# Fusion attention: the layer-norm scaling of the samples moves from the scalar engine to the vector engine, and the statistics hand-off is shortened to match

A Trainium2 kernel in raw Bass, reviewed for correctness before it was run.

## The reference

~~~python
import numpy as np
import jax
import jax.numpy as jnp
def _softmax(x, axis=-1):
    return jax.nn.softmax(x, axis=axis)
def _gelu(x):
    return jax.nn.gelu(x, approximate=True)
def _silu(x):
    return jax.nn.silu(x)
def _sigmoid(x):
    return jax.nn.sigmoid(x)
def _layernorm(x, axis=-1, eps=1e-05):
    m = jnp.mean(x, axis=axis, keepdims=True)
    v = jnp.var(x, axis=axis, keepdims=True)
    return (x - m) / jnp.sqrt(v + eps)
def _scatter_add(tgt, idx, src, axis=0):
    return tgt.at[idx].add(src)
def _segment_sum(src, seg, n):
    return jax.ops.segment_sum(src, seg, n)
kernel_name = 'mk_early_fusion_embed_d1_tok_img256_r4_4e968b'
def setup_inputs(seed: int=0):
    np.random.seed(seed)
    _w = jnp.asarray
    def _rec_inputs():
        import jax
        import jax.numpy as jnp
        _rk = jax.random.key(seed)
        x = -0.00040386 + 0.999972 * jax.random.normal(jax.random.fold_in(_rk, 1), (64, 128, 64, 3), jnp.float32)
        x_txt = jax.random.randint(jax.random.fold_in(_rk, 51), (64, 77), 0, 100, jnp.int32)
        return (x, x_txt)
    x, x_txt = _rec_inputs()
    def _L0_tok_setup():
        import jax, jax.numpy as jnp
        import numpy as np
        B, T, J, LAT = (128, 128, 64, 64)
        EPS = 1e-05
        def layernorm(x, g, b):
            m = jnp.mean(x, axis=-1, keepdims=True)
            v = jnp.var(x, axis=-1, keepdims=True)
            return (x - m) * jax.lax.rsqrt(v + EPS) * g + b
        def conv2d(x, w, b, pad):
            y = jax.lax.conv_general_dilated(x, w, window_strides=(1, 1), padding=pad, dimension_numbers=('NCHW', 'OIHW', 'NCHW'))
            return y + b[None, :, None, None]
        key = jax.random.key(seed)
        ks = jax.random.split(key, 10)
        s = 0.02
        return {'x': jax.random.normal(ks[0], (B, T, J, 3), dtype=jnp.float32), 'ln0_g': jnp.ones((J * 3,), jnp.float32), 'ln0_b': jnp.zeros((J * 3,), jnp.float32), 'ln1_g': jnp.ones((J * 2,), jnp.float32), 'ln1_b': jnp.zeros((J * 2,), jnp.float32), 'conv1_w': jax.random.normal(ks[1], (T, T, 5, 3), jnp.float32) * s, 'conv1_b': jnp.zeros((T,), jnp.float32), 'conv2_w': jax.random.normal(ks[2], (T, T, 5, 2), jnp.float32) * s, 'conv2_b': jnp.zeros((T,), jnp.float32), 'conv3_w': jax.random.normal(ks[3], (2 * T, T, 5, 2), jnp.float32) * s, 'conv3_b': jnp.zeros((2 * T,), jnp.float32), 'out_w': jax.random.normal(ks[4], (2 * J, LAT), jnp.float32) * s, 'out_b': jnp.zeros((LAT,), jnp.float32)}
    _L0_tok_all = _L0_tok_setup()
    _L0_tok_in = {k: v for k, v in _L0_tok_all.items() if k in ('ln0_g', 'ln0_b', 'ln1_g', 'ln1_b', 'conv1_w', 'conv1_b', 'conv2_w', 'conv2_b', 'conv3_w', 'conv3_b', 'out_w', 'out_b')}
    del _L0_tok_all
    def _L0_txt_setup():
        import math
        import jax, jax.numpy as jnp
        import numpy as np
        L, H, D, F, V, S = (4, 8, 64, 256, 100, 512)
        DH = D // H
        EPS = 1e-05
        def positional_encoding(seq_len, d):
            pos = jnp.arange(seq_len, dtype=jnp.float32)[:, None]
            div = jnp.exp(jnp.arange(0, d, 2, dtype=jnp.float32) * (-math.log(10000.0) / d))
            pe = jnp.zeros((seq_len, d), dtype=jnp.float32)
            pe = pe.at[:, 0::2].set(jnp.sin(pos * div))
            pe = pe.at[:, 1::2].set(jnp.cos(pos * div))
            return pe
        def layer_norm(x, g, b):
            mu = jnp.mean(x, axis=-1, keepdims=True)
            var = jnp.mean(jnp.square(x - mu), axis=-1, keepdims=True)
            return (x - mu) * jax.lax.rsqrt(var + EPS) * g + b
        key = jax.random.key(seed)
        ks = jax.random.split(key, 16)
        tokens = jax.random.randint(ks[0], (4, S), 0, V)
        emb = jax.random.normal(ks[1], (V, D), jnp.float32) * 0.02
        emb = emb.at[0].set(0.0)
        def w(k, shape):
            fan = shape[-2] + shape[-1]
            return jax.random.uniform(k, shape, jnp.float32, -1.0, 1.0) * math.sqrt(6.0 / fan)
        return dict(tokens=tokens, emb=emb, Wq=w(ks[2], (L, D, D)), bq=jnp.zeros((L, D)), Wv=w(ks[3], (L, D, D)), bv=jnp.zeros((L, D)), Wo=w(ks[4], (L, D, D)), bo=jnp.zeros((L, D)), W1=w(ks[5], (L, D, F)), b1=jnp.zeros((L, F)), W2=w(ks[6], (L, F, D)), b2=jnp.zeros((L, D)), ln1_g=jnp.ones((L, D)), ln1_b=jnp.zeros((L, D)), ln2_g=jnp.ones((L, D)), ln2_b=jnp.zeros((L, D)), fin_g=jnp.ones((D,)), fin_b=jnp.zeros((D,)))
    _L0_txt_all = _L0_txt_setup()
    _L0_txt_in = {k: v for k, v in _L0_txt_all.items() if k in ('emb', 'Wq', 'bq', 'Wv', 'bv', 'Wo', 'bo', 'W1', 'b1', 'W2', 'b2', 'ln1_g', 'ln1_b', 'ln2_g', 'ln2_b', 'fin_g', 'fin_b')}
    del _L0_txt_all
    def _L0_attn_setup():
        import jax, jax.numpy as jnp
        import numpy as np
        DIM = 64
        HEADS = 4
        HEAD_DIM = DIM // HEADS
        SCALE = HEAD_DIM ** (-0.5)
        key = jax.random.key(seed)
        ks = jax.random.split(key, 9)
        B, N, C = (2, 1024, DIM)
        x = jax.random.normal(ks[0], (B, N, C), dtype=jnp.float32)
        lim = np.sqrt(6.0 / (C + C)).astype(np.float32)
        def w(k):
            return jax.random.uniform(k, (C, C), dtype=jnp.float32, minval=-lim, maxval=lim)
        return {'x': x, 'Wq': w(ks[1]), 'bq': jnp.zeros((C,), jnp.float32), 'Wk': w(ks[2]), 'bk': jnp.zeros((C,), jnp.float32), 'Wv': w(ks[3]), 'bv': jnp.zeros((C,), jnp.float32), 'Wo': w(ks[4]), 'bo': jnp.zeros((C,), jnp.float32)}
    _L0_attn_all = _L0_attn_setup()
    _L0_attn_in = {k: v for k, v in _L0_attn_all.items() if k in ('Wq', 'bq', 'Wk', 'bk', 'Wv', 'bv', 'Wo', 'bo')}
    del _L0_attn_all
    def _L0_ffn_setup():
        import jax, jax.numpy as jnp
        import numpy as np
        C = 64
        HID = 256
        E = 8
        TEMP = 1.0
        key = jax.random.key(seed)
        ks = jax.random.split(key, 7)
        x = jax.random.normal(ks[0], (8, 4096, C), dtype=jnp.float32)
        W1 = jax.random.normal(ks[1], (C, HID), dtype=jnp.float32) * 0.02
        b1 = jnp.zeros((HID,), dtype=jnp.float32)
        Wg = jax.random.normal(ks[2], (HID, E), dtype=jnp.float32) * 0.02
        bg = jnp.zeros((E,), dtype=jnp.float32)
        Wd = jax.random.normal(ks[3], (E, HID, C), dtype=jnp.float32) * 0.02
        bd = jnp.zeros((E, C), dtype=jnp.float32)
        return {'x': x, 'W1': W1, 'b1': b1, 'Wg': Wg, 'bg': bg, 'Wd': Wd, 'bd': bd}
    _L0_ffn_all = _L0_ffn_setup()
    _L0_ffn_in = {k: v for k, v in _L0_ffn_all.items() if k in ('W1', 'b1', 'Wg', 'bg', 'Wd', 'bd')}
    del _L0_ffn_all
    return {'x': x, 'x_txt': x_txt, 'L0_tok_ln0_g': _L0_tok_in['ln0_g'], 'L0_tok_ln0_b': _L0_tok_in['ln0_b'], 'L0_tok_ln1_g': _L0_tok_in['ln1_g'], 'L0_tok_ln1_b': _L0_tok_in['ln1_b'], 'L0_tok_conv1_w': _L0_tok_in['conv1_w'], 'L0_tok_conv1_b': _L0_tok_in['conv1_b'], 'L0_tok_conv2_w': _L0_tok_in['conv2_w'], 'L0_tok_conv2_b': _L0_tok_in['conv2_b'], 'L0_tok_conv3_w': _L0_tok_in['conv3_w'], 'L0_tok_conv3_b': _L0_tok_in['conv3_b'], 'L0_tok_out_w': _L0_tok_in['out_w'], 'L0_tok_out_b': _L0_tok_in['out_b'], 'L0_txt_emb': _L0_txt_in['emb'], 'L0_txt_Wq': _L0_txt_in['Wq'], 'L0_txt_bq': _L0_txt_in['bq'], 'L0_txt_Wv': _L0_txt_in['Wv'], 'L0_txt_bv': _L0_txt_in['bv'], 'L0_txt_Wo': _L0_txt_in['Wo'], 'L0_txt_bo': _L0_txt_in['bo'], 'L0_txt_W1': _L0_txt_in['W1'], 'L0_txt_b1': _L0_txt_in['b1'], 'L0_txt_W2': _L0_txt_in['W2'], 'L0_txt_b2': _L0_txt_in['b2'], 'L0_txt_ln1_g': _L0_txt_in['ln1_g'], 'L0_txt_ln1_b': _L0_txt_in['ln1_b'], 'L0_txt_ln2_g': _L0_txt_in['ln2_g'], 'L0_txt_ln2_b': _L0_txt_in['ln2_b'], 'L0_txt_fin_g': _L0_txt_in['fin_g'], 'L0_txt_fin_b': _L0_txt_in['fin_b'], 'L0_attn_Wq': _L0_attn_in['Wq'], 'L0_attn_bq': _L0_attn_in['bq'], 'L0_attn_Wk': _L0_attn_in['Wk'], 'L0_attn_bk': _L0_attn_in['bk'], 'L0_attn_Wv': _L0_attn_in['Wv'], 'L0_attn_bv': _L0_attn_in['bv'], 'L0_attn_Wo': _L0_attn_in['Wo'], 'L0_attn_bo': _L0_attn_in['bo'], 'L0_ffn_W1': _L0_ffn_in['W1'], 'L0_ffn_b1': _L0_ffn_in['b1'], 'L0_ffn_Wg': _L0_ffn_in['Wg'], 'L0_ffn_bg': _L0_ffn_in['bg'], 'L0_ffn_Wd': _L0_ffn_in['Wd'], 'L0_ffn_bd': _L0_ffn_in['bd']}
def reference(x, x_txt, L0_tok_ln0_g, L0_tok_ln0_b, L0_tok_ln1_g, L0_tok_ln1_b, L0_tok_conv1_w, L0_tok_conv1_b, L0_tok_conv2_w, L0_tok_conv2_b, L0_tok_conv3_w, L0_tok_conv3_b, L0_tok_out_w, L0_tok_out_b, L0_txt_emb, L0_txt_Wq, L0_txt_bq, L0_txt_Wv, L0_txt_bv, L0_txt_Wo, L0_txt_bo, L0_txt_W1, L0_txt_b1, L0_txt_W2, L0_txt_b2, L0_txt_ln1_g, L0_txt_ln1_b, L0_txt_ln2_g, L0_txt_ln2_b, L0_txt_fin_g, L0_txt_fin_b, L0_attn_Wq, L0_attn_bq, L0_attn_Wk, L0_attn_bk, L0_attn_Wv, L0_attn_bv, L0_attn_Wo, L0_attn_bo, L0_ffn_W1, L0_ffn_b1, L0_ffn_Wg, L0_ffn_bg, L0_ffn_Wd, L0_ffn_bd):
    import jax
    import jax.numpy as jnp
    def _L0_tok_ref(x, ln0_g, ln0_b, ln1_g, ln1_b, conv1_w, conv1_b, conv2_w, conv2_b, conv3_w, conv3_b, out_w, out_b):
        import jax, jax.numpy as jnp
        import numpy as np
        B, T, J, LAT = (128, 128, 64, 64)
        EPS = 1e-05
        def layernorm(x, g, b):
            m = jnp.mean(x, axis=-1, keepdims=True)
            v = jnp.var(x, axis=-1, keepdims=True)
            return (x - m) * jax.lax.rsqrt(v + EPS) * g + b
        def conv2d(x, w, b, pad):
            y = jax.lax.conv_general_dilated(x, w, window_strides=(1, 1), padding=pad, dimension_numbers=('NCHW', 'OIHW', 'NCHW'))
            return y + b[None, :, None, None]
        b, t, j, d = x.shape
        h = layernorm(x.reshape(b, t, j * 3), ln0_g, ln0_b).reshape(b, t, j, 3)
        h = jax.nn.relu(conv2d(h, conv1_w, conv1_b, ((2, 2), (1, 1))))
        h = layernorm(h.reshape(b, t, j * 3), ln0_g, ln0_b).reshape(b, t, j, 3)
        h = jax.nn.relu(conv2d(h, conv2_w, conv2_b, ((2, 2), (0, 0))))
        h = layernorm(h.reshape(b, t, j * 2), ln1_g, ln1_b).reshape(b, t, j, 2)
        h = jax.nn.relu(conv2d(h, conv3_w, conv3_b, ((2, 2), (0, 0))))
        h = h.reshape(b, 2 * t, j)
        res = jnp.concatenate([h[:, :t, :], h[:, t:, :]], axis=2)
        res = layernorm(res, ln1_g, ln1_b)
        return res @ out_w + out_b
    def _L0_txt_ref(tokens, emb, Wq, bq, Wv, bv, Wo, bo, W1, b1, W2, b2, ln1_g, ln1_b, ln2_g, ln2_b, fin_g, fin_b):
        import math
        import jax, jax.numpy as jnp
        import numpy as np
        L, H, D, F, V, S = (4, 8, 64, 256, 100, 512)
        DH = D // H
        EPS = 1e-05
        def positional_encoding(seq_len, d):
            pos = jnp.arange(seq_len, dtype=jnp.float32)[:, None]
            div = jnp.exp(jnp.arange(0, d, 2, dtype=jnp.float32) * (-math.log(10000.0) / d))
            pe = jnp.zeros((seq_len, d), dtype=jnp.float32)
            pe = pe.at[:, 0::2].set(jnp.sin(pos * div))
            pe = pe.at[:, 1::2].set(jnp.cos(pos * div))
            return pe
        def layer_norm(x, g, b):
            mu = jnp.mean(x, axis=-1, keepdims=True)
            var = jnp.mean(jnp.square(x - mu), axis=-1, keepdims=True)
            return (x - mu) * jax.lax.rsqrt(var + EPS) * g + b
        B, Sq = tokens.shape
        x = emb[tokens] + positional_encoding(Sq, D)[None]
        scale = 1.0 / math.sqrt(DH)
        for i in range(L):
            q = (x @ Wq[i] + bq[i]).reshape(B, Sq, H, DH).transpose(0, 2, 1, 3)
            k = (x @ Wv[i] + bv[i]).reshape(B, Sq, H, DH).transpose(0, 2, 1, 3)
            v = (x @ Wv[i] + bv[i]).reshape(B, Sq, H, DH).transpose(0, 2, 1, 3)
            scores = jnp.einsum('bhqd,bhkd->bhqk', q, k) * scale
            attn = jax.nn.softmax(scores, axis=-1)
            o = jnp.einsum('bhqk,bhkd->bhqd', attn, v)
            o = o.transpose(0, 2, 1, 3).reshape(B, Sq, D)
            y = o @ Wo[i] + bo[i]
            x = x + layer_norm(y, ln1_g[i], ln1_b[i])
            h = jax.nn.gelu(x @ W1[i] + b1[i], approximate=False)
            y = h @ W2[i] + b2[i]
            x = x + layer_norm(y, ln2_g[i], ln2_b[i])
        return layer_norm(x, fin_g, fin_b)
    def _L0_attn_ref(x, Wq, bq, Wk, bk, Wv, bv, Wo, bo):
        import jax, jax.numpy as jnp
        import numpy as np
        DIM = 64
        HEADS = 4
        HEAD_DIM = DIM // HEADS
        SCALE = HEAD_DIM ** (-0.5)
        B, N, C = x.shape
        x = jnp.clip(x, -10000.0, 10000.0)
        def heads(t):
            return t.reshape(B, N, HEADS, HEAD_DIM).transpose(0, 2, 1, 3)
        q = heads((x @ Wq.T + bq).astype(jnp.float32))
        k = heads((x @ Wk.T + bk).astype(jnp.float32))
        v = heads((x @ Wv.T + bv).astype(jnp.float32))
        attn = jnp.einsum('bhnd,bhmd->bhnm', q, k) * SCALE
        attn = jax.nn.softmax(attn, axis=-1)
        out = jnp.einsum('bhnm,bhmd->bhnd', attn, v)
        out = out.transpose(0, 2, 1, 3).reshape(B, N, C)
        out = out.astype(jnp.bfloat16).astype(jnp.float32)
        return out @ Wo.T + bo
    def _L0_ffn_ref(x, W1, b1, Wg, bg, Wd, bd):
        import jax, jax.numpy as jnp
        import numpy as np
        C = 64
        HID = 256
        E = 8
        TEMP = 1.0
        orig_shape = x.shape
        xf = x.reshape(-1, orig_shape[-1])
        H = jax.nn.gelu(xf @ W1 + b1, approximate=False)
        probs = jax.nn.softmax((H @ Wg + bg) / TEMP, axis=-1)
        assign = jnp.argmax(probs, axis=-1)
        out = jnp.zeros_like(xf)
        for e in range(Wd.shape[0]):
            y = H @ Wd[e] + bd[e]
            sel = (assign == e)[:, None]
            out = out + jnp.where(sel, probs[:, e:e + 1] * y, 0.0)
        return out.reshape(orig_shape)
    h = _L0_tok_ref(x, L0_tok_ln0_g, L0_tok_ln0_b, L0_tok_ln1_g, L0_tok_ln1_b, L0_tok_conv1_w, L0_tok_conv1_b, L0_tok_conv2_w, L0_tok_conv2_b, L0_tok_conv3_w, L0_tok_conv3_b, L0_tok_out_w, L0_tok_out_b)
    h = jnp.concatenate([h, _L0_txt_ref(x_txt, L0_txt_emb, L0_txt_Wq, L0_txt_bq, L0_txt_Wv, L0_txt_bv, L0_txt_Wo, L0_txt_bo, L0_txt_W1, L0_txt_b1, L0_txt_W2, L0_txt_b2, L0_txt_ln1_g, L0_txt_ln1_b, L0_txt_ln2_g, L0_txt_ln2_b, L0_txt_fin_g, L0_txt_fin_b)], axis=1)
    h = h + _L0_attn_ref(_layernorm(h, axis=-1), L0_attn_Wq, L0_attn_bq, L0_attn_Wk, L0_attn_bk, L0_attn_Wv, L0_attn_bv, L0_attn_Wo, L0_attn_bo)
    h = h + _L0_ffn_ref(_layernorm(h, axis=-1), L0_ffn_W1, L0_ffn_b1, L0_ffn_Wg, L0_ffn_bg, L0_ffn_Wd, L0_ffn_bd)
    return h
_drawn_inputs = setup_inputs
def setup_inputs(seed=0):
    import zlib
    import numpy as np
    out = dict(_drawn_inputs(seed))
    spreads = {'L0_tok_ln0_g': (1.0, 0.2),
     'L0_tok_ln0_b': (0.0, 0.1),
     'L0_tok_ln1_g': (1.0, 0.2),
     'L0_tok_ln1_b': (0.0, 0.1),
     'L0_tok_conv1_b': (0.0, 0.1),
     'L0_tok_conv2_b': (0.0, 0.282),
     'L0_tok_conv3_b': (0.0, 0.1),
     'L0_tok_out_b': (0.0, 0.1),
     'L0_txt_bq': (0.0, 0.8),
     'L0_txt_bv': (0.0, 0.1),
     'L0_txt_bo': (0.0, 0.1),
     'L0_txt_b1': (0.0, 0.1),
     'L0_txt_b2': (0.0, 0.1),
     'L0_txt_ln1_g': (1.0, 0.2),
     'L0_txt_ln1_b': (0.0, 0.1),
     'L0_txt_ln2_g': (1.0, 0.2),
     'L0_txt_ln2_b': (0.0, 0.1),
     'L0_txt_fin_g': (1.0, 0.2),
     'L0_txt_fin_b': (0.0, 0.1),
     'L0_attn_bq': (0.0, 0.436),
     'L0_attn_bk': (0.0, 0.8),
     'L0_attn_bv': (0.0, 0.1),
     'L0_attn_bo': (0.0, 0.1),
     'L0_ffn_b1': (0.0, 0.8),
     'L0_ffn_bg': (0.0, 0.35),
     'L0_ffn_bd': (0.0, 0.529)}
    factors = {'L0_txt_emb': 6.778, 'L0_ffn_W1': 8.0, 'L0_ffn_Wg': 8.0, 'L0_ffn_Wd': 8.0}
    for name, (base, spread) in spreads.items():
        noise = np.random.default_rng([zlib.crc32(name.encode()), seed]).standard_normal(out[name].shape)
        drawn = base * np.exp(spread * noise) if base else spread * noise
        out[name] = jnp.asarray(drawn.astype(out[name].dtype))
    for name, factor in factors.items():
        out[name] = (out[name] * factor).astype(out[name].dtype)
    return out
~~~

## The kernel before

This version passed the check below.

Parts that the change does not touch are left out, as marked.

~~~python
from contextlib import ExitStack
import numpy as np
import concourse.bass as bass
from concourse import mybir
F32 = mybir.dt.float32
F32R = mybir.dt.float32r
BF16 = mybir.dt.bfloat16
I32 = mybir.dt.int32
ALU = mybir.AluOpType
ACT = mybir.ActivationFunctionType
AX = mybir.AxisListType
P = 128
EPS = 1e-5
B = 64
T, J, LAT = 128, 64, 64
QUAD = 4
JP = J + 4
class Count:
    def __init__(self, base):
        self.base, self.k = base, 0
    def up(self, by=1):
        self.k += by
        return self.base + self.k
class Program:
# ... lines 25 to 27 left out
    def sb(self, name, shape, dtype=F32):
        return self.ctx.enter_context(self.nc.sbuf_tensor(name, shape, dtype))
    def psum(self, ctx, name, shape, dtype=F32):
        return ctx.enter_context(self.nc.psum_tensor(name, shape, dtype))
    def sem(self, name):
        return self.ctx.enter_context(self.nc.semaphore(name))
# ... lines 34 to 37 left out
def image_branch(p, x, wts, ident, h_img, later_loads):
    nc = p.nc
    TAPS = (15, 10, 10)
    KD = (3, 2, 2)
    COLS = (3, 3, 2, 1)
    OUT_HALVES = (1, 1, 2)
    with ExitStack() as ctx:
        def sb(name, shape, dtype=F32):
            return ctx.enter_context(nc.sbuf_tensor(name, shape, dtype))
# ... lines 47 to 61 left out
        with ExitStack() as setup:
            raw = [setup.enter_context(nc.sbuf_tensor(f"im_raw{c}", [P, OUT_HALVES[c], P * TAPS[c]], F32))
# ... lines 64 to 148 left out
        U = p.quads
# ... lines 150 to 160 left out
        STATS = QUAD
        FULL = STATS + QUAD
        TURN = 3 * FULL + STATS
# ... lines 164 to 169 left out
        with nc.Block() as block:
# ... lines 171 to 185 left out
            def _(dve):
# ... lines 187 to 196 left out
                def normalise(src, size, gain, shift, c, norms, cuts, first=False, by_column=False,
                              half_ready=None):
                    statistics(src, c, half_ready)
                    for b in range(QUAD):
# ... lines 201 to 204 left out
                        dve.scalar_tensor_tensor(out=to, in0=img, scalar=mean_var[:, b, 0:1], in1=by,
                                                 op0=ALU.subtract, op1=ALU.mult).then_inc(dve_step, 1)
                    dve.wait_ge(dve_step, c.up(QUAD))
                    dve.wait_ge(rstd_ready, norms.up())
                    if not first:
                        dve.wait_ge(lo_ready, cuts.up() - 1)
                    for b in range(QUAD):
                        dve.scalar_tensor_tensor(out=normed[:, b, 0:size], in0=scaled[:, b, 0:size],
                                                 scalar=rstd[:, b:b + 1], in1=shift[:],
                                                 op0=ALU.mult, op1=ALU.add).then_inc(normed_ready, 1)
                def last_norm(c, norms):
                    statistics(act_out[2], c)
                    dve.wait_ge(rstd_ready, norms.up())
                    for b in range(QUAD):
                        last = dve.tensor_scalar(res[:, b], act_out[2][:, b], mean_var[:, b, 0:1], rstd[:, b:b + 1],
# ... lines 220 to 229 left out
                def before():
                    dve.memset(power[:], -0.5).then_inc(power_set, 1)
                    c = Count(0)
                    first_norm(0, 0, c, Count(0), Count(0), True)
# ... lines 234 to 255 left out
            def _(pool):
                def rstd_of(norms):
                    pool.wait_ge(var_ready, norms.up())
                    pool.tensor_tensor(rstd[:], var_eps[:], power[:], ALU.pow).then_inc(rstd_ready, 1)
                def lo_of(c, par, cuts):
                    cols = COLS[c]
# ... lines 262 to 336 left out
            def _(pe):
                def conv(c, par, cuts, n, between=None):
                    pe.wait_ge(lo_ready, cuts)
                    hi, lo = a_hi[c][:, par], a_lo[c][:, par]
# ... lines 341 to 400 left out
S_TXT = 77
SP_TXT = S_TXT + 1
D = 64
LAYERS, HEADS, FF, VOCAB = 4, 8, 256, 100
DH = D // HEADS
SEC = {}
# ... lines 407 to 410 left out
W_COLS = _at
W_ATT = SEC["ff1"][0]
ROWS_OF = ("bv", "bo", "ln1_g", "ln1_b", "b2", "ln2_g", "ln2_b")
GROUP = 32
HPT = P // GROUP
TENSORS = HEADS // HPT
# ... lines 417 to 464 left out
def text_branch(p, inputs, ident, h_txt):
    nc, S = p.nc, p.samples
    U = p.quads
    R = S_TXT
    QW = QUAD * SP_TXT
    SCALE = 1.0 / float(np.sqrt(DH))
    with ExitStack() as ctx:
        def sb(name, shape, dtype=F32):
            return ctx.enter_context(nc.sbuf_tensor("tx_" + name, shape, dtype))
# ... lines 474 to 480 left out
        V = sb("V", [P, 2, QUAD, HEADS, DH + 1])
# ... lines 482 to 484 left out
        QP = sb("QP", [P, 2, TENSORS, SP_TXT], F32R)
        mpad = sb("mpad", [R, TENSORS, P], F32R)
        power = sb("power", [P, QUAD])
        with ExitStack() as setup:
            def tmp(name, shape, dtype=F32):
                return setup.enter_context(nc.sbuf_tensor("tx_" + name, shape, dtype))
# ... lines 491 to 502 left out
            with nc.Block() as block:
                @block.gpsimd
                def _(pool):
                    pool.memset(V[:], 1.0).then_inc(cleared, 1)
                    pool.memset(power[:], -0.5).then_inc(cleared, 1)
                    for t in (xT, xTf, oT, QP, mpad):
                        pool.memset(t[:].bitcast(F32), 0.0).then_inc(cleared, 1)
# ... lines 510 to 521 left out
                def _(dve):
# ... lines 523 to 532 left out
                    dve.wait_ge(masks, 8)
                    dve.tensor_tensor(lo_rows[:, 0:1], steps[:, 1:2], steps[:, 2:3], ALU.subtract).then_inc(masks, 1)
                    dve.tensor_tensor(lo_rows[:, 1:2], steps[:, 0:1], steps[:, 1:2], ALU.subtract).then_inc(masks, 1)
                    dve.tensor_tensor(steps[:, 4:5], steps[:, 2:3], steps[:, 3:4], ALU.subtract).then_inc(masks, 1)
                    dve.wait_ge(masks, 11)
                    dve.wait_ge(inputs.small_loaded, inputs.N_SMALL * 16)
# ... lines 539 to 549 left out
                    for src, hi, lo in pairs:
                        dve.tensor_tensor(lo, src, hi.bitcast(F32), ALU.subtract).then_inc(cut, 1)
                    dve.wait_ge(cut, 8)
                    for part in range(2):
# ... lines 554 to 600 left out
        KF = sb("KF", [P, TENSORS, QW], F32R)
        QF = sb("QF", [P, 2, TENSORS, QUAD, SP_TXT], F32R)
        KB = sb("KB", [P, 2, TENSORS, HPT, QW], F32R)
        PT = sb("PT", [P, 2, TENSORS, HPT * SP_TXT])
# ... lines 605 to 613 left out
        HT = sb("HT", [P, 2, 2, QW])
# ... lines 615 to 634 left out
        work = [p.psum(ctx, f"tx_work{k}", [P, 512]) for k in range(2)]
        def sec(m, part, a=0, b=None):
            lo, hi = SEC[m]
            half = (hi - lo) // 2
# ... lines 639 to 652 left out
        def norm_at(l, g, ff):
            return l * (2 * U) + (U if ff else 0) + g
        def ln_stats(dve, n, par, y_psum, bias, between=None):
            dve.wait_ge(y_made, n + 1)
            dve.tensor_tensor(y[:, par], y_psum, of(bias), ALU.add).then_inc(y_set, 1)
# ... lines 658 to 667 left out
            dve.tensor_scalar(neg_mean[:, par], mean_var[:, :, 0], -1.0, None, ALU.mult)
            dve.tensor_scalar(var_eps[:, par], mean_var[:, :, 1], EPS, None, ALU.add).then_inc(y_var, 1)
        def ln_scale(pool, n, par):
            pool.wait_ge(y_var, n + 1)
            pool.tensor_tensor(rstd[:, par], var_eps[:, par], power[0:R], ALU.pow).then_inc(y_rstd, 1)
            pool.wait_ge(y_rstd, n + 1)
            pool.tensor_tensor(neg_mean_rstd[:, par], neg_mean[:, par], rstd[:, par], ALU.mult).then_inc(y_scale, 1)
        def ln_norm(act, n, par, samples=range(QUAD)):
            act.wait_ge(y_scale, n + 1)
# ... lines 677 to 683 left out
        def ln_sum(dve, n, par, g, gain):
            dve.wait_ge(y_normed, n + 1)
            dve.tensor_tensor(yn[:, par], yn[:, par], of(gain), ALU.mult).then_inc(y_gain, 1)
            dve.wait_ge(y_gain, n + 1)
            dve.wait_ge(shifted, n + 1)
# ... lines 689 to 691 left out
        with nc.Block() as block:
            @block.vector
            def _(dve):
# ... lines 695 to 727 left out
                def normalise_o(nb, par, b):
# ... lines 729 to 731 left out
                    dve.tensor_tensor(o_rows[:, par, b].rearrange("p (t j c) -> p t j c", t=TENSORS, j=HPT),
                                      outs[:, :, :, 0:DH],
                                      rsum[:].rearrange("p (t j) -> p t j", t=TENSORS).unsqueeze(3)
                                      .broadcast_to([R, TENSORS, HPT, DH]), ALU.mult).then_inc(o_set, 1)
                y_rows = work[1][0:R, 0:QUAD * D].rearrange("p (b d) -> p b d", b=QUAD)
                dve.memset(out_bank[:], 0.0).then_inc(outs_cleared, 1)
# ... lines 738 to 966 left out
            def _(pe):
# ... lines 968 to 1053 left out
                turn(xs, x_cut, x_turned, 0)
                pe.wait_ge(xT_set, 1)
                pe.wait_ge(w_set, 1)
                for i in range(2):
                    project(0, i)
                with pe.Fori(0, LAYERS) as l:
# ... lines 1060 to 1066 left out
                    def attention(g, par, first, last2, last):
                        n = l * U + g
                        ln = norm_at(l, g - 1, False)
                        for b in range(QUAD):
# ... lines 1071 to 1095 left out
                            if b == 0 and not last:
                                pe.wait_ge(xT_set, n + 2)
                                if first or isinstance(g, int) and g == 1:
                                    pe.wait_ge(v_set, n + 1)
# ... lines 1100 to 1121 left out
                    def feed_forward(g, par, first, last2, last):
# ... lines 1123 to 1130 left out
                        else:
                            pe.wait_ge(w_set, l * 5 + 6)
                            pe.wait_ge(xT_set, n + 2)
                            pe.wait_ge(y_set, norm_at(l, g, True) + 1)
                            for i in range(2):
# ... lines 1136 to 1145 left out
        with nc.Block() as block:
            @block.vector
            def _(dve):
# ... lines 1149 to 1153 left out
                def quad(q, par, first):
# ... lines 1155 to 1162 left out
                    dve.tensor_scalar(neg_mean[:, par], mean_var[:, :, 0], -1.0, None, ALU.mult)
                    dve.tensor_scalar(var_eps[:, par], mean_var[:, :, 1], EPS, None, ALU.add).then_inc(y_var, 1)
                    if not first:
                        gain(q - 1, 1 - par)
# ... lines 1167 to 1169 left out
            def _(pool):
# ... lines 1171 to 1174 left out
                def quad(q, par, first):
                    n = end_at(q)
                    pool.wait_ge(y_var, n + 1)
                    pool.tensor_tensor(rstd[:, par], var_eps[:, par], power[0:R], ALU.pow).then_inc(y_rstd, 1)
                    pool.wait_ge(y_rstd, n + 1)
                    pool.tensor_tensor(neg_mean_rstd[:, par], neg_mean[:, par], rstd[:, par], ALU.mult)\
# ... lines 1181 to 1195 left out
SEQ = T + S_TXT
SEQP = SEQ + 1
TILES = ((0, T), (T, S_TXT))
A_HEADS = 4
A_DH = D // A_HEADS
A_GROUP = 64
A_HPT = P // A_GROUP
A_TENSORS = A_HEADS // A_HPT
A_HALF = A_TENSORS * P
EXPERTS = 8
def live(n):
    return not isinstance(n, int) or 0 <= n < B
def due(value):
    return not isinstance(value, int) or value > 0
def set_stats(dve, rows_of, mean_var, stats, neg_mean, var_eps, aggregated, var_ready, m, between=None):
    for t, (_, n) in enumerate(TILES):
        dve.bn_stats(stats[0:n, t], rows_of(m, t))
    if between:
        between()
    dve.drain()
    for t, (_, n) in enumerate(TILES):
        last = dve.bn_aggr(mean_var[0:n, t], stats[0:n, t])
    last.then_inc(aggregated, 1)
    dve.wait_ge(aggregated, m + 1)
    dve.tensor_scalar(neg_mean[:], mean_var[:, :, 0], -1.0, None, ALU.mult)
    dve.tensor_scalar(var_eps[:], mean_var[:, :, 1], EPS, None, ALU.add).then_inc(var_ready, 1)
class AttentionInputs:
    MATS = ("Wq", "Wk", "Wv", "Wo")
    def __init__(self, p, wts):
        self.nc, self.wts = p.nc, wts
        self.raw = p.sb("at_raw", [D, len(self.MATS), 2 * D])
        self.bv, self.bo = p.sb("at_bv", [P, D]), p.sb("at_bo", [D + 1, D])
        self.cols = p.sb("at_cols", [P, 8])
        self.loaded = p.sem("at_loaded")
        self.N = 2 * len(self.MATS) + 2 + 2 * A_HEADS * 3
    def load(self, q):
        wts = self.wts
        for k, m in enumerate(self.MATS):
            for half in range(2):
                q.dma_start(self.raw[:, k, half * D:(half + 1) * D], wts[m]).then_inc(self.loaded, 16)
        q.dma_start(self.bv[:], on_all_rows(wts["bv"])).then_inc(self.loaded, 16)
        q.dma_start(self.bo[D:D + 1], row(wts["bo"])).then_inc(self.loaded, 16)
        with self.nc.allow_non_contiguous_dma(reason="biases as columns, beside the heads' rows"):
            for at, m in ((0, "bq"), (4, "bk")):
                for h in range(A_HEADS):
                    t, j = h // A_HPT, h % A_HPT
                    src = wts[m][h * A_DH:(h + 1) * A_DH].rearrange("(n a) -> n a", a=1)
                    for copy in range(3):
                        r = A_GROUP * j + A_DH * copy
                        q.dma_start(self.cols[r:r + A_DH, at + t:at + t + 1], src).then_inc(self.loaded, 16)
def set_scale(pool, neg_mean, var_eps, power, rstd, neg_mean_rstd, var_ready, rstd_ready, scale_ready, m):
    pool.wait_ge(var_ready, m + 1)
    pool.tensor_tensor(rstd[:], var_eps[:], power[:], ALU.pow).then_inc(rstd_ready, 1)
    pool.wait_ge(rstd_ready, m + 1)
    pool.tensor_tensor(neg_mean_rstd[:], neg_mean[:], rstd[:], ALU.mult).then_inc(scale_ready, 1)
def norm_rows(act, rows_of, z, rstd, neg_mean_rstd, scale_ready, normed, m):
    act.wait_ge(scale_ready, m + 1)
    for t, (_, n) in enumerate(TILES):
        last = act.activation(z[0:n, t], rows_of(m, t), ACT.Identity, bias=neg_mean_rstd[0:n, t:t + 1],
                              scale=rstd[0:n, t:t + 1])
    last.then_inc(normed, 1)
def fusion_attention(p, inputs, ident, rows_of):
    nc = p.nc
    SCALE = 1.0 / float(np.sqrt(A_DH))
    with ExitStack() as ctx:
        def sb(name, shape, dtype=F32):
            return ctx.enter_context(nc.sbuf_tensor("at_" + name, shape, dtype))
        def sem(name):
            return p.sem("at_" + name)
        wq, wk = sb("wq", [P, 2, A_HALF], F32R), sb("wk", [P, 2, A_HALF], F32R)
        wv, wo = sb("wv", [P, 2, D], F32R), sb("wo", [D + 1, 2, D], F32R)
        bv, cols = inputs.bv, inputs.cols
        lo_rows, head_rows = sb("lo_rows", [P, 2]), sb("head_rows", [P, A_HPT])
        power = sb("power", [P, 2])
        stats, mean_var = sb("stats", [P, 2, 6]), sb("mean_var", [P, 2, 2])
        var_eps, rstd = sb("var_eps", [P, 2]), sb("rstd", [P, 2])
        neg_mean, neg_mean_rstd = sb("neg_mean", [P, 2]), sb("neg_mean_rstd", [P, 2])
        z = sb("z", [P, 2, D])
        xs = sb("xs", [P, 2, 2 * D], F32R)
        xT = sb("xT", [P, SEQP], F32R)
        qk_lo = sb("qk_lo", [P, 2, SEQP], F32R)
        KF = sb("KF", [P, A_TENSORS, SEQP], F32R)
        QF = sb("QF", [P, 2, A_TENSORS, SEQP], F32R)
        KB = sb("KB", [P, 2, A_TENSORS, A_HPT, SEQP], F32R)
        QP = sb("QP", [P, 2, A_TENSORS, SEQP], F32R)
        mpad = sb("mpad", [P, 2, A_TENSORS, P], F32R)
        PT = sb("PT", [P, 2, A_TENSORS, A_HPT * SEQP])
        V = sb("V", [P, 2, 2, A_HEADS, A_DH + 1])
        oU = sb("oU", [P, SEQP])
        rsum = sb("rsum", [P, 2, A_HEADS])
        o_rows = sb("o_rows", [P, 2, 2, P], BF16)
        oT = sb("oT", [D + 1, SEQP], F32R)
        ident_bf = sb("ident_bf", [P, P], BF16)
        scores = p.psum(ctx, "at_scores", [P, 2, 512])
        scores_t = p.psum(ctx, "at_scores_t", [P, 2, 512])
# ... lines 1291 to 1294 left out
        with ExitStack() as setup:
            def tmp(name, shape, dtype=F32):
                return setup.enter_context(nc.sbuf_tensor("at_" + name, shape, dtype))
# ... lines 1298 to 1305 left out
            with nc.Block() as block:
# ... lines 1307 to 1311 left out
                def _(pool):
                    pool.memset(V[:], 1.0).then_inc(cleared, 1)
                    pool.memset(power[:], -0.5).then_inc(cleared, 1)
                    for t in (xT, QP, mpad):
                        pool.memset(t[:].bitcast(F32), 0.0).then_inc(cleared, 1)
# ... lines 1317 to 1334 left out
                def _(dve):
# ... lines 1336 to 1344 left out
                    dve.wait_ge(masks, 8)
                    dve.tensor_tensor(lo_rows[:, 0:1], steps[:, 1:2], steps[:, 2:3], ALU.subtract).then_inc(masks, 1)
                    dve.tensor_tensor(lo_rows[:, 1:2], steps[:, 0:1], steps[:, 1:2], ALU.subtract).then_inc(masks, 1)
                    dve.tensor_tensor(steps[:, 4:5], steps[:, 2:3], steps[:, 3:4], ALU.subtract).then_inc(masks, 1)
                    dve.wait_ge(masks, 11)
                    dve.wait_ge(inputs.loaded, inputs.N * 16)
                    dve.tensor_tensor(cols[:, 4:6], cols[:, 4:6], steps[:, 4:5].broadcast_to([P, 2]), ALU.add)\
                        .then_inc(ones_set, 1)
                    dve.wait_ge(w_hi, 1)
                    dve.tensor_tensor(lo[:], turn, hi[:].bitcast(F32), ALU.subtract).then_inc(w_lo, 1)
                    dve.tensor_copy(wo[D:D + 1, 0], bo[D:D + 1]).then_inc(w_lo, 1)
                    dve.wait_ge(w_lo, 2)
                    for part, src in ((0, hi), (1, lo)):
                        for k, dst in ((0, wq), (1, wk)):
                            place_heads(dve, dst[:, part:part + 1], src[:, k:k + 1].bitcast(F32), A_DH, A_GROUP, placed)
                        dve.tensor_copy(wv[:, part], src[:, 2].bitcast(F32))
                        dve.tensor_copy(wo[0:D, part], src[0:D, 3].bitcast(F32))
                    dve.tensor_tensor(wo[D:D + 1, 1], bo[D:D + 1], wo[D:D + 1, 0].bitcast(F32), ALU.subtract)
                    dve.wait_ge(ones_set, 1)
                    for at, who in ((0, 0), (4, 1)):
                        dve.tensor_scalar(cols[:, at + 2:at + 4], cols[:, at:at + 2], lo_rows[:, who:who + 1],
                                          None, ALU.mult)
        aggregated, var_ready, rstd_ready, scale_ready, z_ready, x_hi, x_cut, x_turned, xT_set = (
            sem("aggregated"), sem("var_ready"), sem("rstd_ready"), sem("scale_ready"), sem("z_ready"), sem("x_hi"),
            sem("x_cut"), sem("x_turned"), sem("xT_set"))
        projected, lo_part, qk_cut, k_split, v_made, v_set = (
            sem("projected"), sem("lo_part"), sem("qk_cut"), sem("k_split"), sem("v_made"), sem("v_set"))
        scored, max_set, max_turned, q_set = sem("scored"), sem("max_set"), sem("max_turned"), sem("q_set")
        out_copied, outs_turned = sem("out_copied"), sem("outs_turned")
        scored_t, exped, weighed, sums_inv, o_set, o_turned, oT_set, y_made, y_added = (
            sem("scored_t"), sem("exped"), sem("weighed"), sem("sums_inv"), sem("o_set"), sem("o_turned"),
            sem("oT_set"), sem("y_made"), sem("y_added"))
        def each_step(eng, step):
            for n in range(-3, 2):
                step(n, n % 2)
            with eng.Fori(1, B // 2 - 2) as i:
                step(i * 2, 0)
                step(i * 2 + 1, 1)
            for n in range(B - 4, B + 1):
                step(n, n % 2)
        with nc.Block() as block:
            @block.vector
            def _(dve):
# ... lines 1388 to 1403 left out
                    dst = QF[:, par, t] if is_q else KF[:, t]
                    dve.wait_ge(lo_part, m * 4 + (i + 1))
                    if i == 0 and due(m * 2):
                        dve.wait_ge(k_split, m * 2)
                    dve.scalar_tensor_tensor(out=dst, in0=work[(i + 1) % 2][:, 0:SEQP],
                                             scalar=cols[:, (0 if is_q else 4) + t:(1 if is_q else 5) + t],
                                             in1=qk_lo[:, i % 2].bitcast(F32), op0=ALU.add, op1=ALU.subtract)\
                        .then_inc(qk_cut, 1)
                def set_v(m, par):
                    dve.wait_ge(v_made, m + 1)
                    if due(m - 1):
                        dve.wait_ge(weighed, m - 1)
                    for tile, (_, n) in enumerate(TILES):
                        last = dve.tensor_tensor(
                            V[0:n, par, tile, :, 0:A_DH],
                            work[1][0:n, tile * D:(tile + 1) * D].rearrange("p (h c) -> p h c", h=A_HEADS),
                            bv[0:n].rearrange("p (h c) -> p h c", h=A_HEADS), ALU.add)
                    last.then_inc(v_set, 1)
                def normalise_o(m, par):
                    dve.wait_ge(outs_turned, m + 1)
                    if due(m - 1):
                        dve.wait_ge(o_turned, m - 1)
                    dve.reciprocal(rsum[:], outs[:, :, :, A_DH]).then_inc(sums_inv, 1)
                    dve.wait_ge(sums_inv, m + 1)
                    dve.tensor_tensor(o_rows[:, par, :, 0:D].rearrange("p a (h c) -> p a h c", h=A_HEADS), outs[:, :, :, 0:A_DH],
                                      rsum[:].unsqueeze(3).broadcast_to([P, 2, A_HEADS, A_DH]), ALU.mult)\
                        .then_inc(o_set, 1)
                def add_y(m):
                    dve.wait_ge(y_made, m + 1)
                    for tile, (_, n) in enumerate(TILES):
                        last = dve.tensor_tensor(rows_of(m, tile), rows_of(m, tile),
                                                 work[1][0:n, tile * D:(tile + 1) * D], ALU.add)
                    last.then_inc(y_added, 1)
                def step(n, par):
                    if live(n + 3):
                        if due(n + 3):
                            dve.wait_ge(scale_ready, n + 3)
                        set_stats(dve, rows_of, mean_var, stats, neg_mean, var_eps, aggregated, var_ready, n + 3,
                                  between=(lambda: find_max(n + 1, 0)) if live(n + 1) else None)
                    elif live(n + 1):
                        find_max(n + 1, 0)
                    if live(n - 1):
                        add_y(n - 1)
                    if live(n + 1):
                        find_max(n + 1, 1)
                    if live(n + 2):
                        cut_qk(n + 2, 0, par)
                        cut_qk(n + 2, 1, par)
                    if live(n + 1):
                        join_max(n + 1, 1 - par)
                    if live(n + 2):
                        cut_qk(n + 2, 2, par)
                        cut_qk(n + 2, 3, par)
                    if live(n):
                        normalise_o(n, par)
                    if live(n + 2):
                        set_v(n + 2, par)
                each_step(dve, step)
            @block.gpsimd
            def _(pool):
                def step(n, par):
                    if live(n + 3):
                        set_scale(pool, neg_mean, var_eps, power, rstd, neg_mean_rstd, var_ready, rstd_ready,
                                  scale_ready, n + 3)
                    if live(n + 2):
                        m = n + 2
                        if due(m * 2 - 2):
                            pool.wait_ge(scored_t, m * 2 - 2)
                        for t in range(A_TENSORS):
                            pool.wait_ge(qk_cut, m * 4 + (t + 1))
                            pool.tensor_tensor(KB[:, par, t],
                                               KF[:, t].bitcast(F32).unsqueeze(1).broadcast_to([P, A_HPT, SEQP]),
                                               head_rows[:].unsqueeze(2).broadcast_to([P, A_HPT, SEQP]), ALU.mult)\
                                .then_inc(k_split, 1)
                    if live(n + 3):
                        pool.wait_ge(x_hi, n + 4)
                        pool.tensor_tensor(xs[:, :, D:], z[:], xs[:, :, 0:D].bitcast(F32), ALU.subtract)\
                            .then_inc(x_cut, 1)
                each_step(pool, step)
            @block.scalar
            def _(act):
                def exp(m, tile):
# ... lines 1486 to 1498 left out
                                   bias=cols[:, at:at + 1], scale=lo_rows[:, 1 - is_q:2 - is_q]).then_inc(lo_part, 1)
                def step(n, par):
                    if live(n):
                        exp(n, 0)
                    if live(n - 1):
                        act.wait_ge(o_turned, n)
                        if due(n - 1):
                            act.wait_ge(y_made, n - 1)
                        act.activation(oT[0:D, 0:SEQ], work[0][:].bitcast(BF16)[0:D, 0:SEQ], ACT.Copy).then_inc(oT_set, 1)
                    if live(n):
                        exp(n, 1)
                    if live(n + 2):
                        act.wait_ge(x_turned, n + 3)
                        if due(n + 2):
                            act.wait_ge(v_made, n + 2)
                        act.activation(xT[:, 0:SEQ], work[0][:, 0:SEQ], ACT.Copy).then_inc(xT_set, 1)
                        part_lo(n + 2, 0)
                        part_lo(n + 2, 1)
                    if live(n + 3):
                        if due(n + 3):
                            act.wait_ge(x_cut, n + 3)
                        norm_rows(act, rows_of, z, rstd, neg_mean_rstd, scale_ready, z_ready, n + 3)
                    if live(n):
                        act.wait_ge(weighed, n + 1)
                        if due(n):
                            act.wait_ge(outs_turned, n)
                        act.activation(oU[:], outT[:, 0:SEQP], ACT.Copy).then_inc(out_copied, 1)
                    if live(n + 2):
                        part_lo(n + 2, 2)
                        part_lo(n + 2, 3)
                    if live(n + 3):
                        act.wait_ge(z_ready, n + 4)
                        if due(n + 3):
                            act.wait_ge(x_turned, n + 3)
                        act.activation(xs[:, :, 0:D], z[:], ACT.Copy).then_inc(x_hi, 1)
                each_step(act, step)
            @block.tensor
            def _(pe):
                def score(m, par, tile):
                    at, n = TILES[tile]
# ... lines 1539 to 1558 left out
                def turn_x(m):
                    pe.wait_ge(x_cut, m + 1)
                    if due(m):
                        pe.wait_ge(qk_cut, m * 4)
                    if due(m - 2):
                        pe.wait_ge(oT_set, m - 2)
                    for tile, (at, n) in enumerate(TILES):
                        last = pe.transpose(work[0][:, at:at + n], xs[0:n, tile].bitcast(F32), ident[0:n, 0:n])
                    last.then_inc(x_turned, 1)
                def project(m, i):
                    t, wgt = i % 2, wq if i // 2 else wk
                    if i == 0:
                        pe.wait_ge(xT_set, m + 1)
                        if due(m):
                            pe.wait_ge(v_set, m)
# ... lines 1574 to 1688 left out
def experts(p, inputs, ident, rows_of, out):
    nc = p.nc
    HALVES = FF // P
    WIDE = EXPERTS * D
    G = 4
    with ExitStack() as ctx:
        def sb(name, shape, dtype=F32):
            return ctx.enter_context(nc.sbuf_tensor("ex_" + name, shape, dtype))
# ... lines 1697 to 1709 left out
        H = sb("H", [P, 2, HALVES, SEQP])
# ... lines 1711 to 1724 left out
        with ExitStack() as setup:
            def tmp(name, shape, dtype=F32):
                return setup.enter_context(nc.sbuf_tensor("ex_" + name, shape, dtype))
# ... lines 1728 to 1763 left out
        GATE_STEPS = 6
# ... lines 1765 to 1772 left out
        with nc.Block() as block:
            @block.sync
            def _(sp):
                def step(n, k):
                    if k % 2 == 1 and live(n):
                        sp.wait_ge(added, n * 2 + 2)
                        for tile, (at, rows) in enumerate(TILES):
                            sp.dma_start(out[bass.ds(n - 1, 2), at:at + rows].rearrange("b s d -> s b d"),
                                         rows_of(n - 1, tile, 2)).then_inc(stored, 16)
                each_step(sp, step)
                sp.wait_ge(stored, B * 16)
            @block.vector
            def _(dve):
# ... lines 1786 to 1809 left out
                def combine(m, b, par, tile):
# ... lines 1811 to 1818 left out
                    dve.wait_ge(y_summed, m * 2 + (tile + 1))
                    dve.tensor_tensor(rows_of(m, tile), rows_of(m, tile), summed[0:n, tile], ALU.add).then_inc(added, 1)
                def step(n, k):
                    b, par = k % G, k % 2
                    if live(n + 7):
                        if due(n + 7):
                            dve.wait_ge(scale_ready, n + 7)
                        set_stats(dve, rows_of, mean_var, stats, neg_mean, var_eps, aggregated, var_ready, n + 7)
                    if live(n):
# ... lines 1828 to 1834 left out
                QREG = [None]
# ... lines 1836 to 1844 left out
            def _(pool):
                def step(n, k):
# ... lines 1847 to 1854 left out
                    if live(n + 7):
                        pool.wait_ge(x_hi, n + 8)
                        pool.tensor_tensor(xs[:, :, D:], z[:], xs[:, :, 0:D].bitcast(F32), ALU.subtract)\
                            .then_inc(x_cut, 1)
                each_step(pool, step)
            @block.scalar
            def _(act):
                def step(n, k, q):
# ... lines 1863 to 1882 left out
                    if live(n + 6):
                        m = n + 6
                        act.wait_ge(x_turned, m + 1)
                        if due(m - 1):
                            act.wait_ge(up_done, m - 1)
                        act.activation(xT[:, (k + 6) % 2, 0:SEQ], turned_x[:, 0:SEQ], ACT.Copy).then_inc(xT_set, 1)
                    if live(n + 7):
                        m = n + 7
                        if due(m):
                            act.wait_ge(x_cut, m)
                        norm_rows(act, rows_of, z, rstd, neg_mean_rstd, scale_ready, z_ready, m)
                        act.wait_ge(z_ready, m + 1)
                        if due(m):
                            act.wait_ge(x_turned, m)
                        act.activation(xs[:, :, 0:D], z[:], ACT.Copy).then_inc(x_hi, 1)
                    if k % G == G - 1 and live(n + 4):
                        act.wait_ge(gate_sum, q + 1)
# ... lines 1900 to 1908 left out
            def _(pe):
# ... lines 1910 to 1920 left out
                def step(n, k, q):
                    if live(n + 5):
                        m = n + 5
                        pe.wait_ge(xT_set, m + 1)
                        if due(m):
                            pe.wait_ge(gelu_done, m)
# ... lines 1927 to 1938 left out
                    if live(n + 6):
                        m = n + 6
                        pe.wait_ge(x_cut, m + 1)
                        if due(m):
                            pe.wait_ge(xT_set, m)
                        if due(m - 1):
                            pe.wait_ge(logits_copied, m - 1)
                        for tile, (at, rows) in enumerate(TILES):
                            last = pe.transpose(turned_x[:, at:at + rows], xs[0:rows, tile].bitcast(F32),
                                                ident[0:rows, 0:rows])
                        last.then_inc(x_turned, 1)
                    if live(n + 4):
                        for tile, (at, rows) in enumerate(TILES):
# ... lines 1952 to 1956 left out
                    if live(n + 5):
                        m, slot = n + 5, (k + 5) % 8
                        pe.wait_ge(h_cut, m + 1)
                        if live(m + 1):
                            pe.wait_ge(xT_set, m + 2)
                        acc = turned_x[0:EXPERTS, P * 2:P * 2 + SEQP]
                        for half in range(HALVES):
# ... lines 1964 to 1975 left out
IMAGE_WEIGHTS = ("ln0_g", "ln0_b", "ln1_g", "ln1_b", "conv1_w", "conv1_b", "conv2_w", "conv2_b", "conv3_w",
                 "conv3_b", "out_w", "out_b")
TEXT_WEIGHTS = ("emb", "Wq", "bq", "Wv", "bv", "Wo", "bo", "W1", "b1", "W2", "b2", "ln1_g", "ln1_b", "ln2_g",
                "ln2_b", "fin_g", "fin_b")
ATTENTION_WEIGHTS = ("Wq", "bq", "Wk", "bk", "Wv", "bv", "Wo", "bo")
EXPERT_WEIGHTS = ("W1", "b1", "Wg", "bg", "Wd", "bd")
def early_fusion_embed(nc, x, x_txt, pos, weights, out):
    def of(prefix, names):
        return {name: weights[prefix + name] for name in names}
    with ExitStack() as ctx:
        p = Program(nc, ctx, B)
        ident = p.sb("ident", [P, P])
        h_img, h_txt = p.sb("h_img", [T, B, LAT]), p.sb("h_txt", [S_TXT, B, D])
        def rows_of(n, tile, count=None):
            h = h_txt if tile else h_img
            v = h[:, bass.ds(n, count or 1)]
# ... lines 1992 to 2006 left out
def kernel(**inputs):
# ... lines 2008 to 2013 left out
    dram = {name: nc.dram_tensor(name, a.shape, _mybir.dt.from_np(a.dtype), kind="ExternalInput").ap()
            for name, a in arrays.items()}
    out = nc.dram_tensor("out", (B, T + S_TXT, D), F32, kind="ExternalOutput").ap()
# ... lines 2017 to 2021 left out
~~~

## The change

The attention stage normalises each sample before it is cut into high and low parts and turned. The scalar engine did this as `Identity` with scale `rstd` and bias `-mean * rstd`, which needed two more small tensors, a second GpSimd instruction and the semaphore `scale_ready`. The new `norm_z` on the vector engine computes `(x - mean) * rstd` in one `tensor_scalar` per tile, straight from `mean_var` and `rstd`. This takes two activations per sample off the scalar engine, and GpSimd keeps only the power; the expert stage keeps the old route through `set_stats`.

~~~diff
--- before.py
+++ after.py
@@ -1216,9 +1216,10 @@
     for t, (_, n) in enumerate(TILES):
         last = dve.bn_aggr(mean_var[0:n, t], stats[0:n, t])
     last.then_inc(aggregated, 1)
     dve.wait_ge(aggregated, m + 1)
-    dve.tensor_scalar(neg_mean[:], mean_var[:, :, 0], -1.0, None, ALU.mult)
+    if neg_mean is not None:
+        dve.tensor_scalar(neg_mean[:], mean_var[:, :, 0], -1.0, None, ALU.mult)
     dve.tensor_scalar(var_eps[:], mean_var[:, :, 1], EPS, None, ALU.add).then_inc(var_ready, 1)
 class AttentionInputs:
     MATS = ("Wq", "Wk", "Wv", "Wo")
     def __init__(self, p, wts):
@@ -1268,9 +1269,8 @@
         lo_rows, head_rows = sb("lo_rows", [P, 2]), sb("head_rows", [P, A_HPT])
         power = sb("power", [P, 2])
         stats, mean_var = sb("stats", [P, 2, 6]), sb("mean_var", [P, 2, 2])
         var_eps, rstd = sb("var_eps", [P, 2]), sb("rstd", [P, 2])
-        neg_mean, neg_mean_rstd = sb("neg_mean", [P, 2]), sb("neg_mean_rstd", [P, 2])
         z = sb("z", [P, 2, D])
         xs = sb("xs", [P, 2, 2 * D], F32R)
         xT = sb("xT", [P, SEQP], F32R)
         qk_lo = sb("qk_lo", [P, 2, SEQP], F32R)
@@ -1363,10 +1363,10 @@
                     dve.wait_ge(ones_set, 1)
                     for at, who in ((0, 0), (4, 1)):
                         dve.tensor_scalar(cols[:, at + 2:at + 4], cols[:, at:at + 2], lo_rows[:, who:who + 1],
                                           None, ALU.mult)
-        aggregated, var_ready, rstd_ready, scale_ready, z_ready, x_hi, x_cut, x_turned, xT_set = (
-            sem("aggregated"), sem("var_ready"), sem("rstd_ready"), sem("scale_ready"), sem("z_ready"), sem("x_hi"),
+        aggregated, var_ready, rstd_ready, z_ready, x_hi, x_cut, x_turned, xT_set = (
+            sem("aggregated"), sem("var_ready"), sem("rstd_ready"), sem("z_ready"), sem("x_hi"),
             sem("x_cut"), sem("x_turned"), sem("xT_set"))
         projected, lo_part, qk_cut, k_split, v_made, v_set = (
             sem("projected"), sem("lo_part"), sem("qk_cut"), sem("k_split"), sem("v_made"), sem("v_set"))
         scored, max_set, max_turned, q_set = sem("scored"), sem("max_set"), sem("max_turned"), sem("q_set")
@@ -1418,8 +1418,16 @@
                             V[0:n, par, tile, :, 0:A_DH],
                             work[1][0:n, tile * D:(tile + 1) * D].rearrange("p (h c) -> p h c", h=A_HEADS),
                             bv[0:n].rearrange("p (h c) -> p h c", h=A_HEADS), ALU.add)
                     last.then_inc(v_set, 1)
+                def norm_z(m):
+                    dve.wait_ge(rstd_ready, m + 1)
+                    if due(m):
+                        dve.wait_ge(x_cut, m)
+                    for t, (_, n) in enumerate(TILES):
+                        last = dve.tensor_scalar(z[0:n, t], rows_of(m, t), mean_var[0:n, t, 0:1], rstd[0:n, t:t + 1],
+                                                 ALU.subtract, ALU.mult)
+                    last.then_inc(z_ready, 1)
                 def normalise_o(m, par):
                     dve.wait_ge(outs_turned, m + 1)
                     if due(m - 1):
                         dve.wait_ge(o_turned, m - 1)
@@ -1435,11 +1443,9 @@
                                                  work[1][0:n, tile * D:(tile + 1) * D], ALU.add)
                     last.then_inc(y_added, 1)
                 def step(n, par):
                     if live(n + 3):
-                        if due(n + 3):
-                            dve.wait_ge(scale_ready, n + 3)
-                        set_stats(dve, rows_of, mean_var, stats, neg_mean, var_eps, aggregated, var_ready, n + 3,
+                        set_stats(dve, rows_of, mean_var, stats, None, var_eps, aggregated, var_ready, n + 3,
                                   between=(lambda: find_max(n + 1, 0)) if live(n + 1) else None)
                     elif live(n + 1):
                         find_max(n + 1, 0)
                     if live(n - 1):
@@ -1448,8 +1454,10 @@
                         find_max(n + 1, 1)
                     if live(n + 2):
                         cut_qk(n + 2, 0, par)
                         cut_qk(n + 2, 1, par)
+                    if live(n + 3):
+                        norm_z(n + 3)
                     if live(n + 1):
                         join_max(n + 1, 1 - par)
                     if live(n + 2):
                         cut_qk(n + 2, 2, par)
@@ -1462,10 +1470,10 @@
             @block.gpsimd
             def _(pool):
                 def step(n, par):
                     if live(n + 3):
-                        set_scale(pool, neg_mean, var_eps, power, rstd, neg_mean_rstd, var_ready, rstd_ready,
-                                  scale_ready, n + 3)
+                        pool.wait_ge(var_ready, n + 4)
+                        pool.tensor_tensor(rstd[:], var_eps[:], power[:], ALU.pow).then_inc(rstd_ready, 1)
                     if live(n + 2):
                         m = n + 2
                         if due(m * 2 - 2):
                             pool.wait_ge(scored_t, m * 2 - 2)
@@ -1513,12 +1521,8 @@
                             act.wait_ge(v_made, n + 2)
                         act.activation(xT[:, 0:SEQ], work[0][:, 0:SEQ], ACT.Copy).then_inc(xT_set, 1)
                         part_lo(n + 2, 0)
                         part_lo(n + 2, 1)
-                    if live(n + 3):
-                        if due(n + 3):
-                            act.wait_ge(x_cut, n + 3)
-                        norm_rows(act, rows_of, z, rstd, neg_mean_rstd, scale_ready, z_ready, n + 3)
                     if live(n):
                         act.wait_ge(weighed, n + 1)
                         if due(n):
                             act.wait_ge(outs_turned, n)
~~~

## The check

The check is the build for the chip, then a run in the instruction-level simulator with its race detector on. The run must end, and the outputs must be finite and agree with the reference within bounds. The ways it can end:

A. it passes
B. a data race: two accesses to the same memory (SBUF, PSUM or DRAM) that nothing orders, a PSUM bank conflict among them
C. a semaphore race: a wait that different increments can meet, or an increment or clear that is not ordered with a wait and can change what the wait sees
D. deadlock or hang: instructions wait on each other for ever, whether the build finds the cycle, the simulator stops, or the run times out
E. NaN or inf turns up in an output or on the way
F. wrong values: finite, but they differ from the reference by more than the check allows
G. a read of memory that was never written or still holds another tile's data, or an access out of bounds
H. the build refuses the kernel: no space, an operand or instruction that the hardware rules do not allow, or a check of the builder such as low-precision accumulation
I. the chip stops the program with an error

## The review, before the run

Write m = n + 3 for the sample that is normalised in step n.

**`z`.** The vector engine now writes it. ACT reads it for `x_hi`, and Pool reads it for `x_cut`.
- Write to read: ACT still does `act.wait_ge(z_ready, n + 4)`, which is m + 1. `last.then_inc(z_ready, 1)` adds one per sample, on the second tile's instruction.
- Read to next write: `dve.wait_ge(x_cut, m)` means Pool has finished sample m-1. Pool had itself waited for `x_hi` ≥ m, so ACT's read is covered too.
- m = 0 skips the wait through `due`.

**`rstd`.** Pool writes it after `var_ready` ≥ m+1, and `norm_z` waits for `rstd_ready` ≥ m+1. Pool's next write cannot overtake the read. The next `var_ready` comes later in the vector queue, behind a `dve.drain()`. Pool has also passed `x_hi`, which follows `z_ready` of the same sample.

**`var_eps`.** The wait on `scale_ready` before `set_stats` is gone. `norm_z(m-1)` has already waited for `rstd_ready` ≥ m in the previous step. Pool's read of the old value is therefore complete before `set_stats(m)` writes again.

**`mean_var`.** The Trainium skill's VectorE page warns that a per-partition scalar written by the same engine can be read stale. `wait_ge(aggregated, m + 1)` lies between `bn_aggr` and `norm_z`. The next `bn_aggr` comes after a drain.

**`xs`.** ACT loses its own `x_cut` wait. `x_turned` ≥ m remains before the copy, and `turn_x(m-1)` waited for `x_cut` ≥ m. Both readers are ordered.

**Ordering lost on ACT.** The `oU` copy and `part_lo(n+2, 2..3)` no longer follow `scale_ready`. That wait gave them only `set_stats(n+3)` and `find_max(n+1, 0)` on the vector side, plus Pool's power and product for sample n+3 and Pool work already implied by `x_turned`. They have `weighed`, `outs_turned` and the projection hand-off for their own data. `norm_z` touches no PSUM.

**Deadlock.** This deserves the closest trace, since the vector queue now blocks in mid-step.
- In steady state `norm_z(n+3)` follows `cut_qk(n+2, 0..1)`, which waits for `lo_part` from ACT step n.
- That needed xT(n+2), hence `x_turned` ≥ n+3, hence `x_cut` ≥ n+3. The `x_cut` wait is already met.
- `rstd_ready` ≥ n+4 needs Pool to begin step n. Its step n-1 work (KB of n+1, `x_cut` of n+2) rests on `qk_cut` from vector step n-1, `scored_t` ≥ 2n and `x_hi` of n+2, all reached. `var_ready` ≥ n+4 was raised earlier in the same vector step.
- ACT's late wait for `z_ready` needs nothing after `norm_z`. Of the cuts, Pool's KB(n+2) needs only the first two, which precede `norm_z`.
- Start: at n = -3 the chain is stats, power, `norm_z(0)`, `x_hi`, `x_cut`, with no cycle.
- End: n = 60 handles m = 63, and n = 61 and later skip all parts alike.

**Counts.** The five prologue steps, 29 double trips (n = 2..59) and five epilogue steps give 64 increments each of `rstd_ready`, `z_ready`, `x_hi` and `x_cut`. Each has one producer.

**Operands.** `rows_of(m, t)` is [n, 64], like `z[0:n, t]`. Both pointer scalars are fp32 [n, 1] and start at partition 0. Dynamic rows on this engine were already used by `bn_stats`. The image branch's `last_norm` uses the same form of `tensor_scalar`.

**Unwritten rows.** ACT copies all of `z`, rows 77 to 127 of the second tile included, and `norm_z` writes no more rows than `norm_rows` did. Any clearing is in setup code not shown and not changed. Dropping two small tensors moves addresses, which matters only if those rows were never cleared. The transposes read `xs[0:n]` only.

**Numerics.** Subtract then multiply is at least as accurate as the folded bias. `experts` still passes a real `neg_mean`.

The least trusted place is the mid-step wait in `norm_z`, because part of the PE order is not shown; its inputs nevertheless trace back to completed work.

A 90%, B 3%, C 1%, D 2%, E 0.5%, F 1%, G 1%, H 1%, I 0.5%.

Forecast: A.

## The result

The version passed the check. It also gave the right result on a Trainium2 chip.

## Why

The version passed, and it gave the right result on the chip. What follows is read from the code; no variant of the change was run.

**The new wait in the vector queue.** In step n, `norm_z(n + 3)` stands after `cut_qk(n + 2, 0, par)` and `cut_qk(n + 2, 1, par)`. It waits for `rstd_ready` and `x_cut`, both raised by Pool.

- For n ≥ -2, the cuts have already waited on `lo_part`, which ACT raises behind `act.wait_ge(x_turned, n + 3)`.
- `turn_x(n + 2)` waited for `x_cut` ≥ n+3. Pool had therefore issued the last instruction of its step n-1.
- Pool's next instruction is `pool.wait_ge(var_ready, n + 4)`. The vector engine met that wait earlier in the same step, inside `set_stats`.

So nothing behind `norm_z` is needed to release it. At n = -3 there is no `x_cut` wait, because `due` is false for 0, and the power is Pool's first work in this block.

A likely slip is a threshold one too high. If `dve.wait_ge(x_cut, m)` had been m+1, the vector engine would wait for Pool's cut of the sample it has yet to normalise. Pool would wait for `x_hi`, ACT for `z_ready`, and `z_ready` for `norm_z` itself (not run).

**`z` with a new writer.** ACT's line `act.wait_ge(z_ready, n + 4)` was a wait on its own engine and is now the hand-off from the vector engine. Deleting it together with `norm_rows` as a leftover would have let ACT copy `z` too early (not run). In the other direction, `x_cut` ≥ m covers Pool's read of the previous sample. It also covers ACT's read, since Pool's cut waits for `x_hi`.

**`var_eps` and `rstd` without `scale_ready`.** The old vector wait at the head of the step kept `set_stats` from overwriting `var_eps` under Pool. Now `dve.wait_ge(rstd_ready, m + 1)` in the previous step's `norm_z` does this. `rstd` is safe because Pool passes `pool.wait_ge(x_hi, n + 4)`, which follows `z_ready` for the same sample, before its next power.

**`mean_var` as a scalar on the engine that wrote it.** `dve.wait_ge(aggregated, m + 1)` stands between `bn_aggr` and `norm_z`, and `dve.drain()` precedes the next `bn_aggr`. The Trainium skill's VectorE page reports stale reads of a [P, 1] statistic that the next vector instruction uses with nothing between.

**`xs`.** ACT lost its own `x_cut` wait before overwriting the high half. `x_turned` ≥ m remains, and PE waited for `x_cut` ≥ m before that turn. The new `z_ready` also implies it.

**Counts.** Steps n = -3 to 60 handle samples 0 to 63: five before the loop, 58 in its 29 trips and one after. `rstd_ready`, `z_ready`, `x_hi` and `x_cut` each rise 64 times, one producer each. The `neg_mean` instruction now skipped carried no increment, so `var_ready` keeps its count.

**Numbers.** `ALU.subtract, ALU.mult` computes (x - mean) * rstd, which equals the old scale and bias in exact arithmetic. `experts` still passes a real `neg_mean`.

Not settled here: ACT copies all rows of `z`, and `norm_z` writes only 77 rows of the second tile. `norm_rows` wrote the same rows, so anything that clears the other rows lies in code that is not shown and that the change leaves alone. Whether the change saves time is not shown.

## On a chip

A simulator pass alone does not show how a chip orders a same-engine read of a fresh [P, 1] statistic; the Trainium skill's VectorE page measured such reads stale on trn2 when nothing stood between, and no longer so with a semaphore between. Here the code puts `dve.wait_ge(aggregated, m + 1)` between them, and the chip run gave the right result. How far that one run speaks for other timings rests on nothing shown.

## The review in hindsight

The forecast was right. The deciding step was the trace of the mid-step wait: "That needed xT(n+2), hence `x_turned` ≥ n+3, hence `x_cut` ≥ n+3. The `x_cut` wait is already met." The matching step for the removed semaphore was to find a replacement for its protection of `var_eps`: "`norm_z(m-1)` has already waited for `rstd_ready` ≥ m in the previous step."

One step was longer than it needed to be. For Pool's entry into step n, the review listed the conditions of Pool's earlier work, `scored_t` ≥ 2n among them, called them "all reached", and kept a doubt "because part of the PE order is not shown". That doubt could be closed for this wait. In Pool's step the `x_cut` instruction follows the KB work and its `scored_t` wait, so `x_cut` ≥ n+3 alone shows that Pool had passed them.

## What to carry to other kernels

When work moves to another engine and a semaphore goes with it, list every overwrite that semaphore held back, and name the wait that now does so; here `rstd_ready` took over for `var_eps`. A wait that looked like an engine waiting on itself may become the only hand-off, so keep it until its readers are checked. For a new wait inside a busy queue, show that nothing it needs depends, directly or through another engine, on work that stands behind it in its own queue.
